# A change to a kernel

A Trainium2 kernel in Tile for eight cores. Each change is traced through the code before it is run; then its result is given, and at the end why.

## The inputs

From the reference program:

~~~python
kernel_name = 'mk_macaron_d1_jaxref_r4_291074'
~~~

The reference program's inputs, by name, type and shape, before any split over the cores:

~~~text
L0_attn_hidden_states: bfloat16 [2, 1024, 512]
L0_attn_W_in: bfloat16 [512, 4640]
L0_attn_b_in: bfloat16 [4640]
L0_attn_conv_w: bfloat16 [2560, 4]
L0_attn_conv_b: bfloat16 [2560]
L0_attn_A_log: bfloat16 [32]
L0_attn_D_param: bfloat16 [32]
L0_attn_dt_bias: bfloat16 [32]
L0_attn_norm_w: bfloat16 [2048]
L0_attn_W_out: bfloat16 [2048, 512]
L0_attn_b_out: bfloat16 [512]
L0_attn_mup_vector: bfloat16 [4640]
L0_ffn_gate_w: bfloat16 [8, 512]
L0_ffn_expert_w: bfloat16 [8, 512, 512]
L0_ffn_expert_b: bfloat16 [8, 512]
~~~

## The kernel

This version passes the check below.

~~~python
from concourse import bass, mybir
from concourse.libnrt import (
    PhysicalAddress,
    get_dma_mask_from_physical,
    logical_to_physical_core_id,
)
BF = mybir.dt.bfloat16
F32 = mybir.dt.float32
ACT = mybir.ActivationFunctionType
OP = mybir.AluOpType
EPS = 1e-5
E, D, H = 8, 512, 32
NZ, NX, NCH = 16, 20, 36
def input_shard_spec():
    return {"L0_attn_hidden_states": ("core_a", ("core_b", "hbm"), None)}
def _peer(arm, rank):
    logical = arm.logical - arm.logical % 8 + rank
    phys = logical_to_physical_core_id(logical, arm.node_id_4, trn_type="TRN2")
    return PhysicalAddress.from_phys(phys), get_dma_mask_from_physical(arm.pa.phys, phys)
def _mask_from(arm, rank):
    logical = arm.logical - arm.logical % 8 + rank
    phys = logical_to_physical_core_id(logical, arm.node_id_4, trn_type="TRN2")
    return get_dma_mask_from_physical(phys, arm.pa.phys)
def _bits(m):
    return bin(m).count("1")
def kernel(tc, ins, outs):
    with (
        tc.sbuf_pool(name="const", bufs=1) as cp,
        tc.sbuf_pool(name="big", bufs=1) as bp,
        tc.sbuf_pool(name="work", bufs=2) as wp,
        tc.psum_pool(name="ps", bufs=4) as pp,
    ):
        with tc.manual_schedule(engines={mybir.EngineType.PE}):
            _body(tc, ins, outs, cp, bp, wp, pp)
def _body(tc, ins, outs, cp, bp, wp, pp):
    nc = tc.nc
    out = outs[0]
    v, s, g, t = nc.vector, nc.scalar, nc.gpsimd, nc.tensor
    pid = nc.vector.partition_id()
    count = [0]
    def psum(shape, dt=F32, tag=None):
        if tag is None:
            tag = "my"[count[0] % 2]
            count[0] += 1
        return pp.tile(shape, dt, name="ps_" + tag, tag="ps_" + tag)
    q = nc.sync
    xin = cp.tile([128, 2, D], BF, name="xin")
    for c in range(2):
        q.dma_start(out=xin[:, c], in_=ins["L0_attn_hidden_states"][0, c * 128 : (c + 1) * 128])
    gw8 = cp.tile([8, D], BF, name="gw8")
    q.dma_start(out=gw8[:], in_=ins["L0_ffn_gate_w"][:, :])
    we = bp.tile([128, E, 4, D], BF, name="we")
    def load_expert(e):
        q.dma_start(out=we[:, e], in_=ins["L0_ffn_expert_w"][e].rearrange("(k p) o -> p k o", p=128))
    load_expert(0)
    load_expert(1)
    eb = cp.tile([8, D], BF, name="eb")
    q.dma_start(out=eb[:], in_=ins["L0_ffn_expert_b"][:, :])
    load_expert(2)
    load_expert(3)
    rows = cp.tile([128, 128], BF, name="rows")
    v.memset(rows[:], 0.0)
    ROW_B, ROW_M, ROW_CB, ROW_N = 0, 36, 72, 92
    q.dma_start(out=rows[0:36], in_=ins["L0_attn_b_in"][0:4608].rearrange("(r c) -> r c", c=128))
    q.dma_start(out=rows[36:72], in_=ins["L0_attn_mup_vector"][0:4608].rearrange("(r c) -> r c", c=128))
    q.dma_start(out=rows[72:92], in_=ins["L0_attn_conv_b"][:].rearrange("(r c) -> r c", c=128))
    q.dma_start(out=rows[92:108], in_=ins["L0_attn_norm_w"][:].rearrange("(r c) -> r c", c=128))
    cwr = cp.tile([NX, 128, 4], BF, name="cwr")
    q.dma_start(out=cwr[:], in_=ins["L0_attn_conv_w"][:, :].rearrange("(r c) k -> r c k", c=128))
    load_expert(4)
    load_expert(5)
    hb = cp.tile([128, 5, H], BF, name="hb")
    for i, src in enumerate(
        (
            ins["L0_attn_b_in"][4608:4640],
            ins["L0_attn_mup_vector"][4608:4640],
            ins["L0_attn_dt_bias"][:],
            ins["L0_attn_A_log"][:],
            ins["L0_attn_D_param"][:],
        )
    ):
        q.dma_start(out=hb[:, i], in_=src.partition_broadcast(128))
    load_expert(6)
    load_expert(7)
    w_in = ins["L0_attn_W_in"]
    wx = bp.tile([128, 4, 2592], BF, name="wx")
    for c0, c1 in ((2048, 2592), (0, 512), (512, 1024), (1024, 1536), (1536, 2048)):
        q.dma_start(out=wx[:, :, c0:c1], in_=w_in[:, 2048 + c0 : 2048 + c1].rearrange("(k p) c -> p k c", p=128))
    s.preload_act_table_set("natural_log_exp_and_others")
    gat = bp.tile([128, 7, 2, D], BF, name="gat")
    halo_in = cp.tile([3, D], BF, name="halo_in")
    st_in = bp.tile([128, 3, 512], BF, name="st_in")
    dec_in = cp.tile([128, 2, 8], F32, name="dec_in")
    ident = cp.tile([128, 128], BF, name="ident")
    g.memset(ident[:], 0.0)
    g.affine_select(ident[:], ident[:], [[-1, 128]], OP.not_equal, 1.0, base=0, channel_multiplier=1)
    onesb = cp.tile([128, 128], BF, name="onesb")
    g.memset(onesb[:], 1.0)
    epsc = cp.tile([128, 1], F32, name="epsc")
    g.memset(epsc[:], EPS)
    upper = cp.tile([128, 128], F32, name="upper")
    g.memset(upper[:], 1.0)
    g.affine_select(upper[:], upper[:], [[1, 128]], OP.is_ge, 0.0, base=0, channel_multiplier=-1)
    ones = cp.tile([128, 128], F32, name="ones")
    g.memset(ones[:], 1.0)
    causal = cp.tile([128, 4, 128], BF, name="causal")
    g.memset(causal[:], 0.0)
    g.affine_select(causal[:], causal[:], [[0, 4], [1, 128]], OP.is_ge, -30000.0, base=0, channel_multiplier=-1)
    mean_w = cp.tile([128, 128], BF, name="mean_w")
    g.memset(mean_w[:], 1.0 / 256)
    sel = cp.tile([128, 128], BF, name="sel")
    g.memset(sel[:], 0.0)
    for i in range(4):
        g.memset(sel[i * 32 : i * 32 + 12, i * 32 : (i + 1) * 32], 1.0)
    flags = cp.tile([128, 8, 4], F32, name="flags")
    g.memset(flags[:], 0.0)
    fv = flags[:].rearrange("p (b k) d -> p b k d", b=2)
    g.memset(fv[:, :, 1:, 0], 1.0)
    for d in range(1, 4):
        g.memset(fv[:, :, : 4 - d, d], 1.0)
    lpre = bp.tile([128, 2, 8, 32], BF, name="lpre")
    rpre = bp.tile([128, 2, 8, 32], BF, name="rpre")
    g.memset(lpre[:], 1.0)
    g.memset(rpre[:], 1.0)
    g.memset(lpre[:, :, :, 24:32], 0.0)
    g.memset(rpre[:, :, :, 24:32], 0.0)
    g.memset(gat[:], 0.0)
    cc_cm = tc.collective(
        replica_groups=[list(range(8))], shared_outs=[halo_in[:], st_in[:], gat[:], dec_in[:]], sems=6
    )
    cc = cc_cm.__enter__()
    idle = bp.tile([128, 512], BF, name="idle", tag="cfar")
    v.memset(idle[:], 0.0)
    pins = {"six": [], "silu": [], "late": []}
    stage = ["six"]
    def act6(*a, **k):
        i = s.activation(*a, **k)
        pins[stage[0]].append(i.ins)
        return i
    NOSYNC = mybir.DependencyInfo(mybir.DependencyClass.NoSync, mybir.DependencyReason.DATA)
    def table(name, earlier):
        load = s.preload_act_table_set(name)
        for i in earlier:
            tc.add_manual_dep(load.ins, i.name, NOSYNC, reason="table set")
        return load.ins
    def behind(load, ins_list):
        for i in ins_list:
            tc.add_manual_dep(i, load.name, NOSYNC, reason="table set")
    SYNC = mybir.DependencyInfo(mybir.DependencyClass.Sync, mybir.DependencyReason.DATA)
    normed, aggr, rstd = [], [], []
    def layernorm(src, dst):
        with tc.high_priority():
            return _layernorm(src, dst)
    def _layernorm(src, dst):
        st = wp.tile([128, 6], F32, name="ln_st")
        i = v.bn_stats(st[:], src)
        if aggr:
            tc.add_manual_dep(i.ins, aggr[-1].ins.name, NOSYNC, reason="chunks in turn")
        mv = wp.tile([128, 2], F32, name="ln_mv")
        aggr.append(v.bn_aggr(mv[:], st[:]))
        ls = wp.tile([128, 1], F32, name="ln_ls")
        i = act6(ls[:], mv[:, 1:2], ACT.Ln, bias=epsc[:])
        if rstd:
            tc.add_manual_dep(i.ins, rstd[-1].ins.name, NOSYNC, reason="chunks in turn")
        rs = wp.tile([128, 1], F32, name="ln_rs")
        rstd.append(act6(rs[:], ls[:], ACT.Exp, scale=-0.5))
        normed.append(v.tensor_scalar(dst, src, mv[:, 0:1], rs[:], OP.subtract, OP.mult))
        return mv, rs
    def transpose4(dst, src):
        ps = psum([128, 4, 128], BF)
        for k in range(4):
            t.transpose(ps[:, k], src[:, k * 128 : (k + 1) * 128], ident[:])
        v.tensor_copy(dst, ps[:])
    def warm(n):
        for _ in range(n):
            ps = psum([128, 512])
            t.matmul(ps[:], idle[:, :128], idle[:], start=True, stop=True)
    class Moe:
        def __init__(self, c, src, first):
            self.c, self.src, self.first = c, src, first
            self.acc_in = src
            self.gx, self.gbc = gx[:, c], gbc[:, c]
        def inputs(self):
            self.lt = None
            if self.first:
                self.lt = wp.tile([128, 4, 128], BF, name="moe_lt", tag="bw")
                transpose4(self.lt[:], self.src)
            xh = wp.tile([128, D], BF, name="moe_xh")
            self.mv, self.rs = layernorm(self.src, xh[:])
            self.xh = xh
        def turn(self):
            self.xt = wp.tile([128, 4, 128], BF, name="moe_xt")
            transpose4(self.xt[:], self.xh[:])
        def gates(self):
            with tc.high_priority():
                self._gates()
        def _gates(self):
            lt = self.lt or self.xt
            lg = psum([128, 8])
            for k in range(4):
                t.matmul(lg[:], lt[:, k], gwt[:, k], start=k == 0, stop=k == 3)
            ls = wp.tile([128, 8], F32, name="moe_ls")
            if self.first:
                nm = wp.tile([128, 1], F32, name="moe_nm")
                v.tensor_scalar(nm[:], self.mv[:, 0:1], -1.0, None, OP.mult)
                v.scalar_tensor_tensor(ls[:], sgw[:], nm[:], lg[:], OP.mult, OP.add)
                v.tensor_scalar(ls[:], ls[:], self.rs[:], None, OP.mult)
            else:
                v.tensor_copy(ls[:], lg[:])
            top = wp.tile([128, 8], F32, name="moe_top")
            v.max(top[:], ls[:])
            neg = wp.tile([128, 1], F32, name="moe_neg")
            v.tensor_scalar(neg[:], top[:, 0:1], -1.0, None, OP.mult)
            ex = wp.tile([128, 8], F32, name="moe_ex")
            act6(ex[:], ls[:], ACT.Exp, bias=neg[:])
            gt = wp.tile([128, 8], F32, name="moe_gt")
            sm = wp.tile([128, 1], F32, name="moe_sm")
            v.scalar_tensor_tensor(gt[:], ls[:], top[:, 1:2], ex[:], OP.is_ge, OP.mult, accum_out=sm[:])
            rc = wp.tile([128, 1], F32, name="moe_rc")
            v.reciprocal(rc[:], sm[:])
            v.tensor_scalar(gt[:], gt[:], rc[:], 0.5, OP.mult, OP.mult)
            self.gb = wp.tile([128, 8], BF, name="moe_gb")
            v.tensor_copy(self.gb[:], gt[:])
            self.gt = gt
        def rows(self):
            gp = psum([8, 128], BF)
            t.transpose(gp[:], self.gb[:], ident[:])
            self.gtt = wp.tile([8, 128], BF, name="moe_gtt")
            act6(self.gtt[:], gp[:], ACT.Copy)
        def spread(self, es, pool=()):
            n = len(es)
            ps = psum([128, n, 128])
            for j, e in enumerate(es):
                t.matmul(ps[:, j], ident[:8, e : e + 1].to_broadcast([8, 128]), self.gtt[:], start=True, stop=True)
            act6(self.gbc[:, es[0] : es[0] + n], ps[:], ACT.Copy)
            for e in es:
                (g if e in pool else v).tensor_tensor(
                    self.gx[:, e], self.xt[:], self.gbc[:, e].unsqueeze(1).to_broadcast([128, 4, 128]), OP.mult
                )
        def gated(self, es, cols=slice(0, D), dst=None, between=None):
            n = cols.stop - cols.start
            ps = psum([128, n])
            t.matmul(ps[:], self.gtt[:], eb[:, cols], start=True, stop=False)
            for e in es:
                for k in range(4):
                    t.matmul(
                        ps[:], self.gx[:, e, k], we[:, e, k, cols], start=False, stop=e == es[-1] and k == 3,
                    )
                if between and e in between:
                    between[e]()
            v.tensor_tensor(xa[self.c][:, cols] if dst is None else dst, ps[:], self.acc_in[:, cols], OP.add)
        def expert(self, e, dst=None, cols=slice(0, D)):
            ps = psum([128, cols.stop - cols.start])
            for k in range(4):
                t.matmul(ps[:], self.xt[:, k], we[:, e, k, cols], start=k == 0, stop=k == 3)
            self.evac = v.scalar_tensor_tensor(
                xa[self.c][:, cols] if dst is None else dst, ps[:], self.gt[:, e : e + 1],
                self.acc_in[:, cols], OP.mult, OP.add,
            )
            if dst is None and cols.stop - cols.start == D:
                self.acc_in = xa[self.c][:]
    xa = [bp.tile([128, D], F32, name="xa%d" % c) for c in range(2)]
    warm(6)
    gwt = cp.tile([128, 4, 8], BF, name="gwt")
    ps = psum([128, 4, 8], BF)
    for k in range(4):
        t.transpose(ps[:, k], gw8[:, k * 128 : (k + 1) * 128], ident[:8, :8])
    v.tensor_copy(gwt[:], ps[:])
    gx = bp.tile([128, 2, E, 4, 128], BF, name="gx", tag="ee")
    gbc = bp.tile([128, 2, E, 128], BF, name="gbc", tag="cdec")
    m1 = [Moe(c, xin[:, c], True) for c in range(2)]
    m1[0].inputs()
    warm(1)
    m1[0].turn()
    ps = psum([128, 8])
    for k in range(4):
        t.matmul(ps[:], onesb[:], gwt[:, k], start=k == 0, stop=k == 3)
    sgw = cp.tile([128, 8], F32, name="sgw")
    v.tensor_copy(sgw[:], ps[:])
    m1[0].gates()
    m1[1].inputs()
    m1[0].expert(0)
    m1[1].turn()
    m1[1].gates()
    m1[0].expert(1)
    m1[1].expert(0)
    m1[1].expert(1)
    anchor = m1[1].evac.ins.name
    for m in m1:
        m.expert(2)
    m1[1].rows()
    m1[0].rows()
    m1[0].expert(3)
    m1[1].spread(range(4, 8))
    m1[1].expert(3)
    m1[0].spread(range(4, 8))
    def late(i):
        tc.add_manual_dep(i.ins, anchor, NOSYNC, reason="parameters wait")
    m1[1].gated(range(4, 8))
    ps = psum([128, 128], BF)
    t.transpose(ps[:], rows[:], ident[:])
    pv = cp.tile([128, 128], F32, name="pv")
    v.tensor_copy(pv[:], ps[:])
    cwk = cp.tile([NX, 4, 128], BF, name="cwk")
    late(v.tensor_copy(cwk[:], cwr[:].rearrange("r c k -> r k c")))
    ps = psum([128, 4, NX], BF)
    for k in range(4):
        t.transpose(ps[:, k], cwk[:, k], ident[:NX, :NX])
    cw = cp.tile([128, NX, 4], BF, name="cw")
    v.tensor_tensor(
        cw[:],
        ps[:].rearrange("p k r -> p r k"),
        pv[:, ROW_M + NZ : ROW_M + NCH].unsqueeze(2).to_broadcast([128, NX, 4]),
        OP.mult,
    )
    i64 = cp.tile([128, 64], BF, name="i64")
    v.tensor_tensor(i64[:], ident[:, 0:64], ident[:, 64:128], OP.add)
    dgb = bp.tile([128, 4, 4, 128], BF, name="dgb")
    for i in range(4):
        g.tensor_tensor(
            dgb[:, i],
            ident[:].unsqueeze(1).to_broadcast([128, 4, 128]),
            cw[:, 16 + i].unsqueeze(2).to_broadcast([128, 4, 128]),
            OP.mult,
        )
    dgx = bp.tile([128, 16, 4, 64], BF, name="dgx")
    for i in range(0, 16, 2):
        g.tensor_tensor(
            dgx[:, i : i + 2].rearrange("p a k c -> p (a k) c"),
            i64[:].unsqueeze(1).to_broadcast([128, 8, 64]),
            cw[:, i : i + 2].rearrange("p a k -> p (a k)").unsqueeze(2).to_broadcast([128, 8, 64]),
            OP.mult,
        )
    cws = cp.tile([128, NX], F32, name="cws")
    v.tensor_reduce(cws[:], cw[:], mybir.AxisListType.X, OP.add)
    cb = cp.tile([128, NX], F32, name="cb")
    v.tensor_tensor(cb[:], cws[:], pv[:, ROW_B + NZ : ROW_B + NCH], OP.mult)
    v.tensor_tensor(cb[:], cb[:], pv[:, ROW_CB : ROW_CB + NX], OP.add)
    cbx = cp.tile([128, 8, 2], F32, name="cbx")
    cbv = cb[:, 0:16].rearrange("p (a b) -> p a b", b=2)
    v.tensor_copy(cbx[0:64, :, 0], cbv[0:64, :, 0])
    v.tensor_copy(cbx[64:128, :, 0], cbv[0:64, :, 1])
    v.tensor_copy(cbx[0:64, :, 1], cbv[64:128, :, 1])
    v.tensor_copy(cbx[64:128, :, 1], cbv[64:128, :, 0])
    zb = cp.tile([128, NZ], F32, name="zb")
    v.tensor_tensor(zb[:], pv[:, ROW_B : ROW_B + NZ], pv[:, ROW_M : ROW_M + NZ], OP.mult)
    vf = cp.tile([128, 4], F32, name="vf")
    late(v.tensor_copy(vf[:], flags[:, bass.ds(pid, 1), :].rearrange("p a d -> p (a d)")))
    vs = vf[:, 1:4]
    vm1 = cp.tile([128, 1], F32, name="vm1")
    v.tensor_scalar(vm1[:], vf[:, 0:1], -1.0, None, OP.add)
    hb0 = cp.tile([128, NX], F32, name="hb0")
    v.tensor_scalar(hb0[:, 0:4], pv[:, ROW_B + NZ + 16 : ROW_B + NCH], vm1[:], None, OP.mult)
    v.tensor_scalar(hb0[:, 4:20], pv[:, ROW_B + NZ : ROW_B + NZ + 16], vm1[:], None, OP.mult)
    bsum = cp.tile([128, 4], F32, name="bsum")
    v.tensor_reduce(bsum[:], ident[:].rearrange("p (b q) -> p q b", q=4), mybir.AxisListType.X, OP.add)
    bmask = bp.tile([128, 4, 128], BF, name="bmask", tag="stAb")
    late(v.tensor_copy(bmask[:], bsum[:].unsqueeze(2).to_broadcast([128, 4, 128])))
    dtb = cp.tile([128, H], F32, name="dtb")
    late(v.tensor_tensor(dtb[:], hb[:, 0], hb[:, 1], OP.mult))
    v.tensor_tensor(dtb[:], dtb[:], hb[:, 2], OP.add)
    nega = cp.tile([128, H], F32, name="nega")
    act6(nega[:], hb[:, 3], ACT.Exp)
    v.tensor_scalar(nega[:], nega[:], -1.0, None, OP.mult)
    xt = bp.tile([128, 4, 262], BF, name="xt")
    XS = (slice(0, 128), slice(131, 259))
    xhs = []
    def norm_chunk(c):
        xh = wp.tile([128, D], BF, name="m_xh", tag="moe_xh")
        layernorm(xa[c][:], xh[:])
        xhs.append(xh)
    def hsmall(name):
        return bp.tile([128, 2, H], F32, name=name)
    lw, dt, dA, lnd, wexp = map(hsmall, ("lw", "dt", "dA", "lnd", "wexp"))
    u, au, ew = map(hsmall, ("u", "au", "ew"))
    cv = bp.tile([128, 2, 2, H], F32, name="cv")
    rem = bp.tile([128, 2, 2, H], F32, name="rem")
    rowsT = bp.tile([128, 2, 2, 2, 128], BF, name="rowsT")
    lT = rowsT[:, :, 0]
    rT = bp.tile([128, 2, 2, 4, 128], BF, name="rT", tag="rT")
    cdec = bp.tile([128, 2, 2, 4, 128], BF, name="cdec", tag="cdec")
    dec = bp.tile([128, 2, 8], F32, name="dec")
    ee = bp.tile([128, 2, 2, 4, 4, 128], BF, name="ee", tag="ee")
    def dt_of(c):
        with tc.high_priority():
            _dt_of(c)
    def _dt_of(c):
        dtp = psum([128, H])
        for k in range(4):
            t.matmul(dtp[:], xt[:, k, XS[c]], wx[:, k, 2560:2592], start=k == 0, stop=k == 3)
        v.tensor_tensor(u[:, c], dtp[:], hb[:, 1], OP.mult)
        v.tensor_tensor(u[:, c], u[:, c], dtb[:], OP.add)
        v.scalar_tensor_tensor(au[:, c], u[:, c], -1.0, u[:, c], OP.mult, OP.max)
        act6(au[:, c], au[:, c], ACT.Exp, scale=-1.0)
        v.tensor_scalar(ew[:, c], au[:, c], 1.0, None, OP.add)
        act6(lw[:, c], ew[:, c], ACT.Ln)
        v.scalar_tensor_tensor(au[:, c], ew[:, c], -1.0, au[:, c], OP.add, OP.subtract)
        v.tensor_tensor(lw[:, c], lw[:, c], au[:, c], OP.subtract)
        v.scalar_tensor_tensor(dt[:, c], u[:, c], 0.0, lw[:, c], OP.max, OP.add)
        v.tensor_tensor(dA[:, c], dt[:, c], nega[:], OP.mult)
        v.tensor_scalar(dA[:, c], dA[:, c], -88.0, None, OP.max)
        v.tensor_scalar(lnd[:, c], dt[:, c], 6e-20, None, OP.max)
        act6(lnd[:, c], lnd[:, c], ACT.Ln)
    def gq(ap):
        return ap.rearrange("p (g q) -> p g q", q=4)
    def cumsum(c):
        with tc.high_priority():
            _cumsum(c)
    def _cumsum(c):
        csp = psum([128, 2, H], tag="m")
        t.matmul(csp[:, 0], upper[:], dA[:, c], start=True, stop=True)
        t.matmul(csp[:, 1], ones[:], dA[:, c], start=True, stop=True)
        v.tensor_copy(cv[:, c, 0], csp[:, 0])
        v.tensor_tensor(cv[:, c, 1], lnd[:, c], csp[:, 0], OP.subtract)
        for w in range(2):
            def part(i):
                tile = lpre if w else rpre
                return tile[:, c, :, w * 12 + i * 4 : w * 12 + i * 4 + 4]
            full, left = gq(cv[:, c, w]), gq(rem[:, c, w])
            v.tensor_copy(part(0), full)
            v.tensor_tensor(left, full, part(0), OP.subtract)
            v.tensor_copy(part(1), left)
            v.tensor_tensor(left, left, part(1), OP.subtract)
            v.tensor_copy(part(2), left)
        v.tensor_tensor(wexp[:, c], cv[:, c, 1], csp[:, 1], OP.add)
        act6(wexp[:, c], wexp[:, c], ACT.Exp)
    turned = {}
    def turn_rows(c):
        with tc.high_priority():
            _turn_rows(c)
    def _turn_rows(c):
        ps = psum([128, 2, 2, 128], BF, tag="m")
        for hf in range(2):
            t.transpose(ps[:, 0, hf], lpre[:, c, hf * 4 : hf * 4 + 4].rearrange("p a b -> p (a b)"), ident[:])
            t.transpose(ps[:, 1, hf], rpre[:, c, hf * 4 : hf * 4 + 4].rearrange("p a b -> p (a b)"), ident[:])
        v.tensor_copy(rowsT[:, c], ps[:])
        for hf in range(2):
            turned[c] = v.tensor_tensor(
                rT[:, c, hf],
                rowsT[:, c, 1, hf].unsqueeze(1).to_broadcast([128, 4, 128]),
                bmask[:],
                OP.mult,
            )
    def decays(c, tag="m"):
        for hf in range(2):
            cps = psum([128, 4, 128], tag=tag)
            t.matmul(cps[:], sel[:], rT[:, c, hf], start=True, stop=True)
            act6(cdec[:, c, hf], cps[:], ACT.Exp)
            act6(dec[:, c, hf * 4 : hf * 4 + 4], cps[:, :, 127], ACT.Exp)
    def scores(c, hf, tag="y"):
        dps = []
        for q4 in range(4):
            dps.append(psum([128, 4, 128], tag=tag))
            t.matmul(dps[q4][:], ident[:], causal[:], start=True, stop=False)
        for q4 in range(4):
            P = slice(q4 * 32, q4 * 32 + 32)
            t.matmul(dps[q4][:], lT[P, c, hf], rT[P, c, hf], start=False, stop=True)
        for q4 in range(4):
            act6(ee[:, c, hf, q4], dps[q4][:], ACT.Exp)
    xb = bp.tile([128, NX, 259], BF, name="xb")
    order = [16, 17, 18, 19] + list(range(16))
    def wx_tile(i, k):
        return wx[:, k, order[i] * 128 : order[i] * 128 + 128]
    def proj_b(i):
        ps = psum([128, 4, 128], tag="m")
        for j in range(4):
            for k in range(4):
                t.matmul(ps[:, j], wx_tile(i + j, k), xt[:, k, XS[1]], start=k == 0, stop=k == 3)
        act6(xb[:, i : i + 4, 131:259], ps[:], ACT.Copy)
    def proj_a(i, tag="m"):
        n = min(3, NX - i)
        ps = psum([128, 3, 131], tag=tag)
        for j in range(n):
            for k in range(4):
                t.matmul(ps[:, j], wx_tile(i + j, k), xt[:, k, 0:131], start=k == 0, stop=k == 3)
        if i < 6:
            act6(xb[:, i : i + n, 3:131], ps[:, :n, 0:128], ACT.Copy)
        else:
            v.tensor_copy(xb[:, i : i + n, 3:131], ps[:, :n, 0:128])
        v.scalar_tensor_tensor(
            xb[:, i : i + n, 0:3], ps[:, :n, 128:131], vf[:, 0:1],
            hb0[:, i : i + n].unsqueeze(2).to_broadcast([128, n, 3]), OP.mult, OP.add,
        )
    norm_chunk(1)
    wz = bp.tile([128, 4, 2048], BF, name="wz")
    for c0 in range(0, 2048, 512):
        i = q.dma_start(out=wz[:, :, c0 : c0 + 512], in_=w_in[:, c0 : c0 + 512].rearrange("(k p) c -> p k c", p=128))
        tc.add_manual_dep(i.ins, normed[-1].ins.name, SYNC, reason="the halo leaves first")
    wo = bp.tile([128, 16, D], BF, name="wo")
    wo_src = ins["L0_attn_W_out"][:, :].rearrange("(t p) o -> p t o", p=128)
    for i in range(0, 16, 8):
        q.dma_start(out=wo[:, i : i + 8], in_=wo_src[:, i : i + 8])
    bo = cp.tile([128, D], BF, name="bo")
    q.dma_start(out=bo[:], in_=ins["L0_attn_b_out"][:].partition_broadcast(128))
    for arm in tc.SwitchCoreId([mybir.EngineType.Pool], n=128):
        me = arm.logical % 8
        pa, mask = _peer(arm, me // 4 * 4 + (me + 1) % 4)
        cc.remote_dma(
            halo_in[:], xhs[0][125:128], remote_sem=cc.sems[0], pid=pa.pnc, routing_id=pa.rid, dma_engine_mask=mask
        )
        cc.wait_inc(
            cc.sems[0], _bits(_mask_from(arm, me // 4 * 4 + (me + 3) % 4)), acquire=[halo_in[:]], expected_ns=2500
        )
    dd = bp.tile([128, 8, 4, 64], BF, name="dd")
    g.memset(dd[:], 0.0)
    for o, r in ((0, 0), (3, 0), (1, 1), (2, 1)):
        R = slice(r * 64, r * 64 + 64)
        g.tensor_tensor(
            dd[R, :, o],
            i64[R].unsqueeze(1).to_broadcast([64, 8, 64]),
            hb[R, 4].rearrange("p (a o) -> p a o", o=4)[:, :, o].unsqueeze(2).to_broadcast([64, 8, 64]),
            OP.mult,
        )
    m1[0].gated(range(4, 8), between={6: lambda: transpose4(xt[:, :, XS[1]], xhs[0][:])})
    norm_chunk(0)
    dt_of(1)
    proj_b(0)
    proj_b(4)
    proj_b(8)
    transpose4(xt[:, :, XS[0]], xhs[1][:])
    proj_b(12)
    hp = psum([128, 4, 4], BF, tag="m")
    for k in range(4):
        t.transpose(hp[:, k, 0:3], halo_in[:, k * 128 : (k + 1) * 128], ident[:3, :3])
    with tc.high_priority():
        v.tensor_copy(xt[:, :, 128:131], hp[:, :, 0:3])
    cumsum(1)
    dt_of(0)
    proj_b(16)
    proj_a(0)
    turn_rows(1)
    proj_a(3)
    scores(1, 0)
    cumsum(0)
    proj_a(6)
    decays(1)
    scores(1, 1)
    turn_rows(0)
    proj_a(9)
    decays(0)
    scores(0, 0)
    scores(0, 1, "m")
    proj_a(12, "y")
    proj_a(15, "y")
    proj_a(18, "y")
    dsend = bp.tile([128, 8], F32, name="dsend")
    v.tensor_tensor(dsend[:], dec[:, 0], dec[:, 1], OP.mult)
    for arm in tc.SwitchCoreId([mybir.EngineType.Pool], n=128):
        me = arm.logical % 8
        total = 0
        for d in range(1, 3):
            pa, mask = _peer(arm, me // 4 * 4 + (me + 4 - d) % 4)
            cc.remote_dma(
                dec_in[:, d - 1], dsend[:], remote_sem=cc.sems[5], pid=pa.pnc, routing_id=pa.rid, dma_engine_mask=mask
            )
            total += _bits(_mask_from(arm, me // 4 * 4 + (me + d) % 4))
        cc.wait_inc(cc.sems[5], total, acquire=[dec_in[:]], expected_ns=2500)
    wst = bp.tile([128, 3, 8], F32, name="wst")
    v.tensor_copy(wst[:, 0], vs[:, 0:1].to_broadcast([128, 8]))
    v.tensor_scalar(wst[:, 1], dec_in[:, 0], vs[:, 1:2], None, OP.mult)
    v.tensor_scalar(wst[:, 2], dec_in[:, 0], vs[:, 2:3], None, OP.mult)
    v.tensor_tensor(wst[:, 2], wst[:, 2], dec_in[:, 1], OP.mult)
    to_silu = table("silu_and_others", pins["six"])
    stage[0] = "silu"
    ssd = bp.tile([128, 4 * 2592], BF, name="ssd", tag="wx")
    xtok = ssd[:, 0:4096].rearrange("p (c n) -> p c n", c=2)
    zs = ssd[:, 4096:8192].rearrange("p (c t i) -> p c t i", c=2, t=NZ)
    btok = ssd[:, 8192:8704].rearrange("p (c n) -> p c n", c=2)
    xs = bp.tile([128, NX, 256], BF, name="xs")
    def conv_bc(i):
        ps = psum([128, 2, 256])
        for j in range(2):
            for k in range(4):
                t.matmul(ps[:, j], dgb[:, i + j, k], xb[:, i + j, k : k + 256], start=k == 0, stop=k == 3)
        for j in range(2):
            act6(xs[:, 16 + i + j], ps[:, j], ACT.Silu, bias=cb[:, 16 + i + j : 17 + i + j])
    lo, hi = slice(0, 64), slice(64, 128)
    def conv_pair(p):
        pa, pb = psum([128, 256], tag="m"), psum([128, 256], tag="y")
        for k in range(4):
            for rows_, tile, cols_, o in (
                (lo, 2 * p, lo, pa), (hi, 2 * p, hi, pb), (lo, 2 * p + 1, hi, pa), (hi, 2 * p + 1, lo, pb),
            ):
                t.matmul(
                    o[cols_], dgx[rows_, tile, k], xb[rows_, 4 + tile, k : k + 256],
                    start=k == 0, stop=k == 3, skip_group_check=True,
                )
        act6(xs[:, 2 * p], pa[:], ACT.Silu, bias=cbx[:, p, 0:1])
        act6(xs[:, 2 * p + 1], pb[:], ACT.Silu, bias=cbx[:, p, 1:2])
    def z_pair(i, tag=None):
        ps = psum([128, 2, 256], tag=tag)
        for j in range(2):
            for k in range(4):
                t.matmul(
                    ps[:, j].rearrange("p (c n) -> p c n", c=2), wz[:, k, (i + j) * 128 : (i + j + 1) * 128],
                    xt[:, k].rearrange("p (c n) -> p c n", c=2)[:, :, 0:128], start=k == 0, stop=k == 3,
                )
        for j in range(2):
            act6(
                zs[:, :, i + j], ps[:, j].rearrange("p (c n) -> p c n", c=2), ACT.Silu,
                scale=pv[:, ROW_M + i + j : ROW_M + i + j + 1], bias=zb[:, i + j : i + j + 1],
            )
    def tok_major(c, tiles, dst):
        ps = psum([128, len(tiles), 128], BF)
        for j, i in enumerate(tiles):
            t.transpose(ps[:, j], xs[:, i, c * 128 : c * 128 + 128], ident[:])
        v.tensor_copy(dst, ps[:].rearrange("p a b -> p (a b)"))
    gs = bp.tile([128, 4, 2, 2, 128], BF, name="gs", tag="dgb")
    def cross():
        gps = [psum([128, 2, 2, 128]) for _ in range(4)]
        for c in range(2):
            for hf in range(2):
                for q4 in range(4):
                    P = slice(q4 * 32, q4 * 32 + 32)
                    sl = slice(c * 128, c * 128 + 128)
                    t.matmul(gps[q4][:, c, hf], xs[P, 16 + hf, sl], xs[P, 18 + hf, sl], start=True, stop=True)
        for q4 in range(4):
            v.tensor_copy(gs[:, q4], gps[q4][:])
    def mix(c):
        return [
            v.tensor_tensor(
                ee[:, c, hf, q4], ee[:, c, hf, q4],
                gs[:, q4, c, hf].unsqueeze(1).to_broadcast([128, 4, 128]), OP.mult,
            )
            for hf in range(2)
            for q4 in range(4)
        ]
    def xtok_quad(p):
        for c in range(2):
            tok_major(c, range(4 * p, 4 * p + 4), xtok[:, c, 4 * p * 128 : (4 * p + 4) * 128])
    conv_bc(0)
    conv_bc(2)
    z_pair(0)
    conv_pair(0)
    conv_pair(1)
    conv_pair(2)
    for c in range(2):
        tok_major(c, (16, 17), btok[:, c])
    cross()
    conv_pair(3)
    xtok_quad(0)
    conv_pair(4)
    conv_pair(5)
    xtok_quad(1)
    conv_pair(6)
    conv_pair(7)
    xtok_quad(2)
    xtok_quad(3)
    z_pair(2)
    XO = {0: 0, 2: 64, 3: 128, 1: 192}
    def xh_tok(c, h):
        o = h // 4 * 256 + XO[h % 4]
        return xtok[:, c, o : o + 64]
    def xs_of(h):
        return h // 4 * 2 + (h % 4 in (1, 3))
    stA = bp.tile([128, 8, 64], F32, name="stA")
    stAb = bp.tile([128, 8, 64], BF, name="stAb", tag="stAb")
    stsend = bp.tile([128, 3, 512], BF, name="stsend")
    sacc = bp.tile([128, 8, 64], F32, name="sacc")
    def b64(ap):
        return ap.unsqueeze(2).to_broadcast([128, 8, 64])
    bws = []
    for c in range(2):
        bw = wp.tile([128, 8, 4, 32], BF, name="bw")
        g.tensor_tensor(
            bw[:],
            btok[:, c].rearrange("p (g s) -> p g s", s=32).unsqueeze(2).to_broadcast([128, 8, 4, 32]),
            gq(wexp[:, c]).unsqueeze(3).to_broadcast([128, 8, 4, 32]),
            OP.mult,
        )
        bws.append(bw)
    def state(c):
        ps = psum([128, 8, 64])
        for h in range(H):
            hf, q4, q_ = h // 16, h // 4 % 4, h % 4
            t.matmul(
                ps[q4 * 32 : q4 * 32 + 32, hf * 4 + q_], bws[c][:, h // 4, q_], xh_tok(c, h),
                start=h // 4 < 4 and q_ == 0, stop=True, skip_group_check=True,
            )
        return ps
    sp = [state(0), state(1)]
    with tc.high_priority():
        v.tensor_copy(stA[:], sp[0][:])
        v.tensor_tensor(sacc[:], stA[:], b64(dec[:, 1]), OP.mult)
        v.tensor_tensor(sacc[:], sacc[:], sp[1][:], OP.add)
        for d in range(3):
            sent = v.tensor_tensor(
                stsend[:, d].rearrange("p (a b) -> p a b", a=8), sacc[:], b64(wst[:, d]), OP.mult
            )
    g.tensor_copy(stAb[:], stA[:])
    for arm in tc.SwitchCoreId([mybir.EngineType.Pool], n=128):
        me = arm.logical % 8
        total = 0
        for d in range(1, 4):
            pa, mask = _peer(arm, me // 4 * 4 + (me + d) % 4)
            cc.remote_dma(
                st_in[:, d - 1], stsend[:, d - 1], remote_sem=cc.sems[1],
                pid=pa.pnc, routing_id=pa.rid, dma_engine_mask=mask,
            )
            total += _bits(_mask_from(arm, me // 4 * 4 + (me + 4 - d) % 4))
        cc.wait_inc(cc.sems[1], total, acquire=[st_in[:]], expected_ns=3500)
    mix(0)
    for c in range(2):
        for hf in range(2):
            v.tensor_tensor(
                cdec[:, c, hf],
                xs[:, 18 + hf, c * 128 : c * 128 + 128].unsqueeze(1).to_broadcast([128, 4, 128]),
                cdec[:, c, hf],
                OP.mult,
            )
    cfar = bp.tile([128, 2, 4, 128], BF, name="cfar", tag="cfar")
    g.tensor_tensor(
        cfar[:].rearrange("p f q i -> p (f q) i"), cdec[:, 1].rearrange("p f q i -> p (f q) i"),
        dec[:, 0].unsqueeze(2).to_broadcast([128, 8, 128]), OP.mult,
    )
    for i in range(4, NZ, 2):
        z_pair(i)
    def y_out(ys, h):
        hf, q4, q_ = h // 16, h // 4 % 4, h % 4
        return ys[q4][(q_ % 2) * 64 : (q_ % 2) * 64 + 64, hf * 2 + q_ // 2]
    def intra(c, ys, quads=range(4)):
        sl = slice(c * 128, (c + 1) * 128)
        for q4 in quads:
            for hf in range(2):
                for q_ in range(4):
                    h = hf * 16 + q4 * 4 + q_
                    t.matmul(
                        y_out(ys, h), dd[:, h // 4, q_], xs[:, xs_of(h), sl],
                        start=hf == 0 and q_ < 2, stop=False, skip_group_check=True,
                    )
                for q_ in range(4):
                    h = hf * 16 + q4 * 4 + q_
                    t.matmul(
                        y_out(ys, h), xh_tok(c, h), ee[:, c, hf, q4, q_], start=False, stop=False,
                        skip_group_check=True,
                    )
    hsum = bp.tile([128, 2, 512], BF, name="hsum", tag="rT")
    hin = hsum[:, 1].rearrange("p (h n) -> p h n", h=8)
    def inter(c, ys):
        terms = [(hin, cfar if c else cdec[:, 0])]
        if c:
            terms.insert(0, (stAb, cdec[:, 1]))
        for state_, dec_ in terms:
            for hf in range(2):
                for q_ in range(4):
                    for q4 in range(4):
                        P = slice(q4 * 32, q4 * 32 + 32)
                        t.matmul(
                            y_out(ys, hf * 16 + q4 * 4 + q_), state_[P, hf * 4 + q_], dec_[P, hf, q_],
                            start=False, stop=True, skip_group_check=True,
                        )
    yb = bp.tile([128, 2, NZ, 128], BF, name="yb", tag="xb")
    yn = bp.tile([128, 2, NZ, 128], BF, name="yn", tag="dgx")
    def pick(ap, q4):
        return ap.rearrange("p (f r) i -> p f r i", f=2)[:, :, q4 * 2 : q4 * 2 + 2]
    def gate(c, ys, q4):
        v.tensor_tensor(
            pick(yb[:, c], q4), ys[q4][:].rearrange("p (f r) i -> p f r i", f=2), pick(zs[:, c], q4), OP.mult
        )
    def rms(c, q4):
        sq = wp.tile([128, 2, 2, 128], BF, name="sq", tag="moe_xt")
        if q4 == 3 or (c and q4 == 1):
            (g if c else v).tensor_tensor(sq[:], pick(yb[:, c], q4), pick(yb[:, c], q4), OP.mult)
        else:
            act6(sq[:], pick(yb[:, c], q4), ACT.Square)
        ps = psum([128, 2, 128], tag="y")
        for r in range(2):
            t.matmul(ps[:], mean_w[:], sq[:, :, r], start=r == 0, stop=r == 1)
        act6(ps[:], ps[:], ACT.Ln, bias=epsc[:])
        rb = wp.tile([128, 2, 128], BF, name="rms_r", tag="moe_xh")
        act6(rb[:], ps[:], ACT.Exp, scale=-0.5)
        v.tensor_tensor(
            pick(yn[:, c], q4), pick(yb[:, c], q4), rb[:].unsqueeze(2).to_broadcast([128, 2, 2, 128]), OP.mult
        )
    def out_proj(c, ps, q4):
        for i in (q4 * 2, q4 * 2 + 1, 8 + q4 * 2, 9 + q4 * 2):
            t.matmul(ps[:], yn[:, c, i], wo[:, i], start=i == 0, stop=i == 15)
        if q4 == 3:
            v.tensor_tensor(xa[c][:], ps[:], xa[c][:], OP.add)
    to_exp = table("natural_log_exp_and_others", pins["silu"])
    stage[0] = "late"
    for c in range(2):
        g.tensor_tensor(xa[c][:], xa[c][:], bo[:], OP.add)
    ysA = [psum([128, 4, 128], tag="y") for _ in range(4)]
    intra(0, ysA)
    with tc.high_priority():
        v.tensor_tensor(hsum[:, 0], st_in[:, 0], st_in[:, 1], OP.add)
        v.tensor_tensor(hsum[:, 1], hsum[:, 0], st_in[:, 2], OP.add)
    for i in mix(1):
        tc.add_manual_dep(i.ins, sent.ins.name, NOSYNC, reason="the states leave first")
    for i in range(16):
        if i < 10:
            x = v.tensor_scalar(wo[:, i], wo[:, i], pv[:, ROW_N + i : ROW_N + i + 1], None, OP.mult)
            tc.add_manual_dep(x.ins, turned[0].ins.name, NOSYNC, reason="the decays first")
        else:
            g.tensor_scalar(wo[:, i], wo[:, i], pv[:, ROW_N + i : ROW_N + i + 1], None, OP.mult)
    ysB = [psum([128, 4, 128], tag="m") for _ in range(4)]
    inter(0, ysA)
    with tc.high_priority():
        for q4 in range(4):
            gate(0, ysA, q4)
    intra(1, ysB, (0, 1, 2))
    rms(0, 0)
    intra(1, ysB, (3,))
    rms(0, 1)
    inter(1, ysB)
    po = [psum([128, D], tag="y"), None]
    rms(0, 2)
    rms(0, 3)
    for q4 in range(4):
        gate(1, ysB, q4)
    out_proj(0, po[0], 0)
    out_proj(0, po[0], 1)
    rms(1, 0)
    out_proj(0, po[0], 2)
    rms(1, 1)
    out_proj(0, po[0], 3)
    rms(1, 2)
    po[1] = psum([128, D], tag="m")
    out_proj(1, po[1], 0)
    rms(1, 3)
    out_proj(1, po[1], 1)
    gx = bp.tile([128, 2, E, 4, 128], BF, name="gx2", tag="ee")
    gbc = bp.tile([128, 2, E, 128], BF, name="gbc2", tag="cdec")
    m2 = [Moe(c, xa[c][:], False) for c in range(2)]
    m2[0].inputs()
    out_proj(1, po[1], 2)
    m2[0].turn()
    out_proj(1, po[1], 3)
    m2[0].gates()
    m2[1].inputs()
    for e in range(3):
        m2[0].expert(e)
    m2[1].turn()
    m2[0].rows()
    m2[0].expert(3)
    m2[1].gates()
    with tc.high_priority():
        m2[0].spread(range(5, 8), pool=(6, 7))
    m2[0].expert(4)
    ob = bp.tile([128, 2, D], BF, name="ob", tag="xt")
    of = out[:, :, :].rearrange("b s d -> (b s) d").rearrange("(r c p) d -> p r c d", c=2, p=128)
    def gather(c, cols, sem):
        for arm in tc.SwitchCoreId([mybir.EngineType.Pool], n=128):
            me = arm.logical % 8
            if me:
                pa, mask = _peer(arm, 0)
                cc.remote_dma(
                    gat[:, me - 1, c, cols], ob[:, c, cols], remote_sem=sem,
                    pid=pa.pnc, routing_id=pa.rid, dma_engine_mask=mask,
                )
            else:
                cc.wait_inc(
                    sem, sum(_bits(_mask_from(arm, r)) for r in range(1, 8)), acquire=[gat[:, :, c, cols]],
                    expected_ns=2500,
                )
        nc.sync.dma_start(out=of[:, 0, c, cols], in_=ob[:, c, cols])
        nc.sync.dma_start(out=of[:, 1:8, c, cols], in_=gat[:, :, c, cols])
    m2[0].gated(
        range(5, 8), dst=ob[:, 0],
        between={5: m2[1].rows, 6: lambda: m2[1].spread(range(4)), 7: lambda: m2[1].spread(range(4, 8))},
    )
    gather(0, slice(0, D), cc.sems[2])
    for i, cols in enumerate((slice(0, 384), slice(384, 512))):
        m2[1].gated(range(8), cols, ob[:, 1, cols])
        gather(1, cols, cc.sems[3 + i])
    behind(to_silu, pins["silu"])
    behind(to_exp, pins["late"])
    cc_cm.__exit__(None, None, None)
~~~

## The check

Each version is built for the chip and then run in the instruction-level simulator with its race detector on. The run must end, and the outputs must be finite and agree with the reference within bounds. A version can fail by a data race, a semaphore race, a deadlock, NaN or inf, wrong values, a read of memory that it has not written, or a refusal by the build. The simulator fills memory that was never written with NaN and refuses most reads of bytes that still belong to an earlier tile. Tile gives a tile its slot at its first write; tiles of one tag take their slots in the order in which the code first writes them, while other ready work may be reordered; a deadlock over slots is found when the kernel is built.

## Change 1, to the kernel above

~~~diff
--- before.py
+++ after.py
@@ -103,9 +103,9 @@
     g.affine_select(upper[:], upper[:], [[1, 128]], OP.is_ge, 0.0, base=0, channel_multiplier=-1)
     ones = cp.tile([128, 128], F32, name="ones")
     g.memset(ones[:], 1.0)
-    causal = cp.tile([128, 4, 128], BF, name="causal")
+    causal = cp.tile([128, 128], BF, name="causal")
     g.memset(causal[:], 0.0)
-    g.affine_select(causal[:], causal[:], [[0, 4], [1, 128]], OP.is_ge, -30000.0, base=0, channel_multiplier=-1)
+    g.affine_select(causal[:], causal[:], [[1, 128]], OP.is_ge, -30000.0, base=0, channel_multiplier=-1)
     mean_w = cp.tile([128, 128], BF, name="mean_w")
     g.memset(mean_w[:], 1.0 / 256)
     sel = cp.tile([128, 128], BF, name="sel")
@@ -122,11 +122,18 @@
     rpre = bp.tile([128, 2, 8, 32], BF, name="rpre")
     g.memset(lpre[:], 1.0)
     g.memset(rpre[:], 1.0)
-    g.memset(lpre[:, :, :, 24:32], 0.0)
-    g.memset(rpre[:, :, :, 24:32], 0.0)
+    g.memset(lpre[:, :, :, 27:32], 0.0)
+    g.memset(rpre[:, :, :, 24:27], -30000.0)
+    g.memset(rpre[:, :, :, 27:32], 0.0)
+    for r in range(1, 4):
+        for pre, sign in ((lpre, 1), (rpre, -1)):
+            ap = pre[:].rearrange("p c g s -> p (c g) s")[:, :, 23 + r]
+            g.affine_select(
+                ap, ap, [[0, 16]], OP.is_ge, 0.0, base=-32 * r if sign > 0 else 32 * r - 1, channel_multiplier=sign
+            )
     g.memset(gat[:], 0.0)
     cc_cm = tc.collective(
-        replica_groups=[list(range(8))], shared_outs=[halo_in[:], st_in[:], gat[:], dec_in[:]], sems=6
+        replica_groups=[list(range(8))], shared_outs=[halo_in[:], st_in[:], gat[:], dec_in[:]], sems=7
     )
     cc = cc_cm.__enter__()
     idle = bp.tile([128, 512], BF, name="idle", tag="cfar")
@@ -199,14 +206,14 @@
             lg = psum([128, 8])
             for k in range(4):
                 t.matmul(lg[:], lt[:, k], gwt[:, k], start=k == 0, stop=k == 3)
-            ls = wp.tile([128, 8], F32, name="moe_ls")
             if self.first:
+                ls = wp.tile([128, 8], F32, name="moe_ls")
                 nm = wp.tile([128, 1], F32, name="moe_nm")
                 v.tensor_scalar(nm[:], self.mv[:, 0:1], -1.0, None, OP.mult)
                 v.scalar_tensor_tensor(ls[:], sgw[:], nm[:], lg[:], OP.mult, OP.add)
                 v.tensor_scalar(ls[:], ls[:], self.rs[:], None, OP.mult)
             else:
-                v.tensor_copy(ls[:], lg[:])
+                ls = lg
             top = wp.tile([128, 8], F32, name="moe_top")
             v.max(top[:], ls[:])
             neg = wp.tile([128, 1], F32, name="moe_neg")
@@ -218,9 +225,12 @@
             v.scalar_tensor_tensor(gt[:], ls[:], top[:, 1:2], ex[:], OP.is_ge, OP.mult, accum_out=sm[:])
             rc = wp.tile([128, 1], F32, name="moe_rc")
             v.reciprocal(rc[:], sm[:])
-            v.tensor_scalar(gt[:], gt[:], rc[:], 0.5, OP.mult, OP.mult)
             self.gb = wp.tile([128, 8], BF, name="moe_gb")
-            v.tensor_copy(self.gb[:], gt[:])
+            if self.first or self.c == 0:
+                v.tensor_scalar(gt[:], gt[:], rc[:], 0.5, OP.mult, OP.mult)
+                v.tensor_copy(self.gb[:], gt[:])
+            else:
+                self.last = v.tensor_scalar(self.gb[:], gt[:], rc[:], 0.5, OP.mult, OP.mult)
             self.gt = gt
         def rows(self):
             gp = psum([8, 128], BF)
@@ -249,16 +259,18 @@
                 if between and e in between:
                     between[e]()
             v.tensor_tensor(xa[self.c][:, cols] if dst is None else dst, ps[:], self.acc_in[:, cols], OP.add)
-        def expert(self, e, dst=None, cols=slice(0, D)):
-            ps = psum([128, cols.stop - cols.start])
+        def expert(self, e, hold=False):
+            ps = psum([128, D])
             for k in range(4):
-                t.matmul(ps[:], self.xt[:, k], we[:, e, k, cols], start=k == 0, stop=k == 3)
-            self.evac = v.scalar_tensor_tensor(
-                xa[self.c][:, cols] if dst is None else dst, ps[:], self.gt[:, e : e + 1],
-                self.acc_in[:, cols], OP.mult, OP.add,
-            )
-            if dst is None and cols.stop - cols.start == D:
+                t.matmul(ps[:], self.xt[:, k], we[:, e, k], start=k == 0, stop=k == 3)
+            def evacuate():
+                self.evac = v.scalar_tensor_tensor(
+                    xa[self.c][:], ps[:], self.gt[:, e : e + 1], self.acc_in, OP.mult, OP.add
+                )
                 self.acc_in = xa[self.c][:]
+            if hold:
+                return evacuate
+            evacuate()
     xa = [bp.tile([128, D], F32, name="xa%d" % c) for c in range(2)]
     warm(6)
     gwt = cp.tile([128, 4, 8], BF, name="gwt")
@@ -354,6 +366,11 @@
     v.tensor_scalar(hb0[:, 4:20], pv[:, ROW_B + NZ : ROW_B + NZ + 16], vm1[:], None, OP.mult)
     bsum = cp.tile([128, 4], F32, name="bsum")
     v.tensor_reduce(bsum[:], ident[:].rearrange("p (b q) -> p q b", q=4), mybir.AxisListType.X, OP.add)
+    bhi = cp.tile([128, 1], F32, name="bhi")
+    v.tensor_reduce(
+        bhi[:], ident[:].rearrange("p (b s) -> p b s", s=32)[:, :, 24:32], mybir.AxisListType.XY, OP.add
+    )
+    v.tensor_scalar(bsum[:], bsum[:], bhi[:], None, OP.max)
     bmask = bp.tile([128, 4, 128], BF, name="bmask", tag="stAb")
     late(v.tensor_copy(bmask[:], bsum[:].unsqueeze(2).to_broadcast([128, 4, 128])))
     dtb = cp.tile([128, H], F32, name="dtb")
@@ -450,11 +467,17 @@
     def scores(c, hf, tag="y"):
         dps = []
         for q4 in range(4):
+            P = slice(q4 * 32, q4 * 32 + 32)
             dps.append(psum([128, 4, 128], tag=tag))
-            t.matmul(dps[q4][:], ident[:], causal[:], start=True, stop=False)
-        for q4 in range(4):
-            P = slice(q4 * 32, q4 * 32 + 32)
-            t.matmul(dps[q4][:], lT[P, c, hf], rT[P, c, hf], start=False, stop=True)
+            t.matmul(dps[q4][:], lT[P, c, hf], rT[P, c, hf], start=True, stop=False, skip_group_check=True)
+        for r in range(4):
+            for q4 in range(4):
+                b = (q4 + r) % 4
+                P = slice(b * 32, b * 32 + 32)
+                t.matmul(
+                    dps[q4][:, :, P], ident[P], causal[P, P].unsqueeze(1).to_broadcast([32, 4, 32]),
+                    start=False, stop=r == 3, skip_group_check=True,
+                )
         for q4 in range(4):
             act6(ee[:, c, hf, q4], dps[q4][:], ACT.Exp)
     xb = bp.tile([128, NX, 259], BF, name="xb")
@@ -518,17 +541,17 @@
     proj_b(4)
     proj_b(8)
     transpose4(xt[:, :, XS[0]], xhs[1][:])
+    cumsum(1)
     proj_b(12)
     hp = psum([128, 4, 4], BF, tag="m")
     for k in range(4):
         t.transpose(hp[:, k, 0:3], halo_in[:, k * 128 : (k + 1) * 128], ident[:3, :3])
     with tc.high_priority():
         v.tensor_copy(xt[:, :, 128:131], hp[:, :, 0:3])
-    cumsum(1)
     dt_of(0)
     proj_b(16)
+    turn_rows(1)
     proj_a(0)
-    turn_rows(1)
     proj_a(3)
     scores(1, 0)
     cumsum(0)
@@ -829,15 +852,19 @@
     out_proj(1, po[1], 3)
     m2[0].gates()
     m2[1].inputs()
-    for e in range(3):
+    for e in range(2):
         m2[0].expert(e)
+    held = [m2[0].expert(2, True)]
     m2[1].turn()
     m2[0].rows()
-    m2[0].expert(3)
+    held.append(m2[0].expert(3, True))
     m2[1].gates()
     with tc.high_priority():
         m2[0].spread(range(5, 8), pool=(6, 7))
-    m2[0].expert(4)
+    held.append(m2[0].expert(4, True))
+    for evacuate in held:
+        evacuate()
+        tc.add_manual_dep(m2[0].evac.ins, m2[1].last.ins.name, NOSYNC, reason="gates first")
     ob = bp.tile([128, 2, D], BF, name="ob", tag="xt")
     of = out[:, :, :].rearrange("b s d -> (b s) d").rearrange("(r c p) d -> p r c d", c=2, p=128)
     def gather(c, cols, sem):
@@ -854,6 +881,7 @@
                     sem, sum(_bits(_mask_from(arm, r)) for r in range(1, 8)), acquire=[gat[:, :, c, cols]],
                     expected_ns=2500,
                 )
+    def store(c, cols):
         nc.sync.dma_start(out=of[:, 0, c, cols], in_=ob[:, c, cols])
         nc.sync.dma_start(out=of[:, 1:8, c, cols], in_=gat[:, :, c, cols])
     m2[0].gated(
@@ -861,9 +889,14 @@
         between={5: m2[1].rows, 6: lambda: m2[1].spread(range(4)), 7: lambda: m2[1].spread(range(4, 8))},
     )
     gather(0, slice(0, D), cc.sems[2])
-    for i, cols in enumerate((slice(0, 384), slice(384, 512))):
+    store(0, slice(0, D))
+    for sem, cols, ready in (
+        (3, slice(0, 256), slice(0, 256)), (4, slice(256, 384), None), (6, slice(384, 512), slice(256, 512)),
+    ):
         m2[1].gated(range(8), cols, ob[:, 1, cols])
-        gather(1, cols, cc.sems[3 + i])
+        gather(1, cols, cc.sems[sem])
+        if ready:
+            store(1, ready)
     behind(to_silu, pins["silu"])
     behind(to_exp, pins["late"])
     cc_cm.__exit__(None, None, None)
~~~

### Trace

1. The hunks, in order.
 - `causal` shrinks from [128,4,128] to [128,128].
 - `lpre`/`rpre` slots 24..26 get block-mask values; slots 27..31 stay 0. `sems` goes from 6 to 7.
 - Second-layer `_gates` reads `lg` in PSUM; for `m2[1]` the final scale writes `gb` directly and is kept as `last`.
 - `expert` drops `dst`/`cols` and gains `hold`.
 - `bhi` is added and `bsum` is raised by it.
 - `scores` issues the lT/rT product first, then 16 small matmuls with K=32 into `dps`.
 - `cumsum(1)` moves before `proj_b(12)`, and `turn_rows(1)` before `proj_a(0)`.
 - Experts 2, 3, 4 of `m2[0]` are held until `m2[1].last`.
 - `gather` is split from `store`; the tail runs in three column pieces on sems 3, 4, 6.

2. Mask values. `ap` is [128,16] (2×8 groups, step 32), matching `[[0, 16]]`. For lpre, base -32r and multiplier 1 keep 1.0 where p >= 32r. For rpre, base 32r-1 and multiplier -1 keep -30000 where p <= 32r-1. r=1 gives slot 24, split at 32; r=2 slot 25, at 64; r=3 slot 26, at 96. The slots hold 1.0 and -30000 beforehand from the memsets, so each read is written. `_cumsum` writes `w * 12 + i * 4` onward: 0..11 in rpre and 12..23 in lpre, never 24 or above. The product adds about -30000 once for each r with j >= 32r and i < 32r, which is exactly block(j) > block(i). Valid pairs get 0·(-30000), 1·0 or 0·0, all exact zeros.

3. Does `bmask` let slots 24..26 through for all four q? After the transpose, partition is group*32 + slot. `ident` viewed [128,4,32] and cut to 24:32 sums to 1 exactly where p%32 >= 24, so `bhi` is 1 there. `OP.max` makes all four `bsum` columns 1 on those rows; elsewhere p%4 == q remains. The fp32 `bhi` is written before `tensor_scalar`. XY reduces the last two dims of [128,4,8] along the free axis, which VectorE can do; one value per partition goes to [128,1].

4. Who else reads those rows? `decays` multiplies `rT` by `sel`, whose ones cover `i * 32 : i * 32 + 12` only. Slots 24..26 meet weight 0 and finite values, so the decays do not change.

5. `scores` arithmetic. The first matmul of each `dps[q4]` has start=True over all 512 columns and 128 partitions, so the bits are set everywhere; later start=False matmuls add, as the Trainium skill's PSUM page states. For b, `ident[P]` [32,128] against `causal[P, P]` broadcast [32,4,32] lands in `dps[q4][:, :, P]` [128,4,32]. Rows outside P get zero; rows inside get the diagonal triangle, 0 where i >= j. Over r=0..3 each q4 meets all four b. With step 2 the full causal mask is rebuilt. Masked sums stay far below zero, since the unmasked part is bounded by 88·128 = 11264 plus small terms; exp gives 0.

6. Do two row tiles now write one bank? Yes: bank q4 receives row tiles q4, q4+1, q4+2, q4+3 (mod 4). The Trainium skill's PSUM page says different row tiles may not access one bank at the same time, and that software must order them. By hand, r=0 issues (bank0,row0), (1,1), (2,2), (3,3); r=1 issues (0,1), (1,2), (2,3), (3,0). (bank0,row1) needs row tile 1, which is busy with (bank1,row1), issued after (bank0,row0) and of equal length: 512 columns then 128 for each. The TensorE page says matmuls start and complete in program order. So (bank0,row0) is complete before (bank1,row1) completes.
 For (bank3,row0) in r=1, row 0's predecessor is (bank0,row0), which ended before (bank3,row3) did. But (bank2,row3) precedes it on the queue and needs row 3, which is held by (bank3,row3) until its end. In-order starts put (bank3,row0) behind that. A middle trip, r=2: (0,2) follows (1,2) of r=1, which started after (0,1). The last, r=3: (3,2) follows (2,3), which needs row 3 free of (1,3), the r=2 user; bank 3's earlier writer (3,1) was issued just before (0,3). (0,3) of r=3 itself waits for (1,3), issued before (3,1).

7. Correction to the last case in step 6. In r=2 the order is (0,2), (1,3), (2,0), (3,1); in r=3 it is (0,3), (1,0), (2,1), (3,2). (2,1) needs row 1, occupied by (3,1), and it precedes (3,2). So (3,1) has streamed before (3,2) starts. Each reuse of a bank therefore has the previous writer's row tile released first by an intermediate instruction. No semaphore does this; it rests on streaming order, and overlap of pipeline drains is not excluded in words. This stays a residual risk, not a finding.

8. The moved calls. `cumsum(1)` needs `dA`, `lnd` of chunk 1 from `dt_of(1)`, issued earlier. Its "m" tile follows `proj_b(0)`, `proj_b(4)`, `proj_b(8)`, which ACT evacuates without needing later PE work. `turn_rows(1)` needs `lpre`/`rpre` of chunk 1 and `bmask`, all earlier. Both carry explicit tags, so the m/y alternation of other tiles stays the same.

9. Gates from PSUM. `v.max` has one PSUM input; `act6` reads PSUM; `scalar_tensor_tensor` takes `ls` from PSUM and `ex` from SBUF, with `top` a pointer scalar. One tensor input from PSUM is legal. Tile orders the two engines' accesses to the bank, and the data chain max → neg → exp → gt does too. `m2[1].gt` stays unscaled, but no `m2[1].expert` exists; `rows` uses `gb`, which is scaled. `m2[0]` has c=0 and keeps the scaled `gt` for its experts.

10. Can holding deadlock? Automatic tiles from `m2[0].turn`: 1 turn, 2 lg, 3 and 4 experts 0 and 1, 5 expert 2 (held), 6 turn, 7 rows, 8 expert 3 (held), 9 lg, 10 spread, 11 expert 4 (held), 12 gated, 13 rows, 14 and 15 spreads. One tag gets 1,3,5h,7,9,11h,13,15; the other 2,4,6,8h,10,12,14. Tile 9 is the last one `m2[1].last` needs; its tag then has only 5h held, and 1, 3, 7 free after ready DVE/ACT work. 11 reuses 3's slot. Tile 13, even under strict rotation, waits for 5's evacuation, which waits only on `last`. No cycle.

11. Held evacuations. Each closure binds its own `ps` and `e`; the loop runs 2, 3, 4 and updates `acc_in` before `gated` reads it. `m2[0].gt` and `m2[1].gt` take the two `moe_gt` buffers, so the held reads keep theirs. The NoSync edge joins two VectorE instructions in a forward direction.

12. Tail. Widths 256+128+128 cover 512. Sems 3, 4, 6 are separate from 0, 1, 2, 5, and index 6 exists with sems=7. `store(1, slice(256, 512))` reads `ob` and `gat` after both pieces are written and acquired on rank 0. Three psum tiles replace two; each is evacuated by its own add.

13. Weighing. Mask algebra, gate reads, slot lifetimes and semaphores close. The riskiest new access is the several row tiles writing one bank in `scores`; it closes by `b = (q4 + r) % 4`, which puts a row tile's earlier user between any two writers of a bank. A strict collision check could still object (B). The forecast is a pass.

Verdict before the run: it passes the check (chance of passing: 73 in 100).

### Result

The version failed with a data race.

~~~text
concourse.bass_interp.WorkerRaceCondition: Worker process crashed during simulation: 5 (exit code 1)
Worker 5 raised bass_rust.PsumBankConflict: PSUM bank conflict (core 4): PE WRITE(ps_y_1015) and the earlier PE WRITE(ps_y_1015) both use PSUM bank 7, partitions 0-31, and nothing orders them: the earlier instruction is PE instruction #508 and engine PE is only synchronized with PE instructions through #450. PSUM collision: two Tensor Engine matmuls from different row tiles (stationary operands at SBUF partitions 0 and 32, tiling mode 32x128) write the same PSUM bank quadrant (partitions 0-127 and 0-127) without ordering. The PE array runs different row tiles of one tiling mode concurrently; o [cut]
Prior Instruction I-1023 :  PE Matmult out=[dt.float32@ps_y_1015_set:[[512, 128], [128, 4], [1, 32]]] in=[dt.bfloat16@causal_165_set:[[128, 32], [0, 4], [1, 32]], dt.bfloat16@ident_151_set:[[128, 32], [1, 128]]] start_tensor_calc=False stop_tensor_calc=False tile_size=(32, 128) tile_position=(0, 0) ldweights=False  layer=timed_kernel
Current Instruction I-1027 :  PE Matmult out=[dt.float32@ps_y_1015_set+32:[[512, 128], [128, 4], [1, 32]]] in=[dt.bfloat16@causal_165_set+4128:[[128, 32], [0, 4], [1, 32]], dt.bfloat16@ident_151_set+4096:[[128, 32], [1, 128]]] start_tensor_calc=False stop_tensor_calc=False tile_size=(32, 128) tile_position=(32, 0) ldweights=False  layer=timed_kernel
Prior Instruction Traceback:
File "kernel.py", line 34, in kernel
_body(tc, ins, outs, cp, bp, wp, pp)
File "kernel.py", line 556, in _body
scores(1, 0)
File "kernel.py", line 477, in scores
t.matmul(
~~~

## Trying a fix

The message says PE WRITE(ps_y_1015) meets an earlier PE WRITE(ps_y_1015) in bank 7 on core 4, unordered. The prior write I-1023 has tile_position (0, 0), the current I-1027 (32, 0). They come from `scores(1, 0)`: with `b = (q4 + r) % 4`, `ident[P]` and `causal[P, P]` start at partition 32*b, so successive r send row tiles into one `dps[q4]`. An intermediate matmul is no ordering; steps 6, 7 and 13 closed this wrongly. This repair keeps each bank on row tile q4. All diagonal triangles are equal, so `causal[P, P]` at q4 serves every column block, given a stationary identity shifted to output block r. Other K<128 groups (`conv_pair`, `cross`, `inter`) already keep one row tile per bank.

~~~diff
--- before.py
+++ after.py
@@ -107,4 +107,8 @@
     g.memset(causal[:], 0.0)
     g.affine_select(causal[:], causal[:], [[1, 128]], OP.is_ge, -30000.0, base=0, channel_multiplier=-1)
+    band = cp.tile([128, 224], BF, name="band")
+    g.memset(band[:], 0.0)
+    for i in range(4):
+        g.tensor_copy(band[i * 32 : i * 32 + 32, 96:128], ident[i * 32 : i * 32 + 32, i * 32 : i * 32 + 32])
     mean_w = cp.tile([128, 128], BF, name="mean_w")
     g.memset(mean_w[:], 1.0 / 256)
@@ -473,8 +477,9 @@
         for r in range(4):
             for q4 in range(4):
-                b = (q4 + r) % 4
-                P = slice(b * 32, b * 32 + 32)
+                P = slice(q4 * 32, q4 * 32 + 32)
+                R = slice(r * 32, r * 32 + 32)
                 t.matmul(
-                    dps[q4][:, :, P], ident[P], causal[P, P].unsqueeze(1).to_broadcast([32, 4, 32]),
+                    dps[q4][:, :, R], band[P, 96 - r * 32 : 224 - r * 32],
+                    causal[P, P].unsqueeze(1).to_broadcast([32, 4, 32]),
                     start=False, stop=r == 3, skip_group_check=True,
                 )
~~~

`band` holds 1 at column 96 + p%32, so its slice from 96 - 32*r is an identity aimed at output block r, zero elsewhere. Every write to `dps[q4]`, the lT/rT product included, then uses row tile q4, where queue order suffices. `band` takes 448 bytes and `causal` 256, below the original 1024. The mask sums are unchanged. What remains is a second fault in the gate reads, held evacuations or tail, which the run never reached; those traced clean. Chance of passing: 86 in 100.

The patched version passed the check.

The run confirms that every write to one `dps[q4]` can use row tile q4 without a report, and that the mask values, the gate reads, the held evacuations and the tail pass beside it; it was not run on a chip. The patch cures the fault. It keeps the sixteen small mask matmuls; it gives up the 448 bytes per partition of `band` and the GpSimd instructions that fill it. No hunk was tested alone.

## Why change 1 failed

The deciding rule is in the Trainium skill's PSUM page: different row tiles may not access one bank at the same time, and software must order them. Disjoint columns do not help, since the bank and the quadrants are shared.

Before the change, each bank of `scores` took one full-height matmul and one from a single 32-row tile, so no two different 32-row tiles met in it.

A chip is at risk: the page measures error 1004 at four or more columns per matmul for such writes in flight together. This pair was not run on one.

The trace in hindsight. Step 6 found the exact hazard, quoted the rule that software must order the writes, then closed it with a timing argument. It assumed that (1,1), issued between (0,0) and (0,1), keeps the two writes of bank 0 apart. Finishing in program order does not keep two matmuls from overlapping: the Trainium skill's TensorE page shows row tiles starting about 4 ns apart and the drain of one matmul overlapping the fill of the next, so (0,0) may still be draining when (0,1) starts.

Step 7 rightly corrected the order that step 6 had given for (3,2), but it then claimed that an intermediate instruction always releases the previous writer's row tile first. That is false for this very pair: between (0,0) and (0,1) stand (1,1), (2,2) and (3,3), and none of them uses row tile 0. Step 7 also admitted that drain overlap was not excluded, yet called it a residual risk. Tile gives two TensorE instructions queue order only, which does not suffice across row tiles. The rule that step 6 quoted should have settled it before the run.

Step 13 named the right line and read it as the cure. Its other closings, on mask algebra, gate reads, slot lifetimes and semaphores, agree with the pass of the patched version.

To carry over. When a matmul takes only some of the array's rows, list for each PSUM bank and quadrant the SBUF start partitions of the operands of the matmuls that write there. Two different row tiles of one tiling mode that write the same bank and quadrant with nothing but queue order between them are a fault, even at disjoint columns.
